# A change to a kernel

A Trainium2 kernel in raw Bass. Each change is traced through the code before it is run; then its result is given, and at the end why.

## The inputs

From the reference program:

~~~python
kernel_name = 'mk_decoder_postln_d1_seqx_r4_51a430'
~~~

The reference program's inputs, by name, type and shape:

~~~text
x: float32 [4, 1024, 256]
ctx_1024: float32 [4, 154, 256]
L0_attn_W_in: float32 [1024, 256]
L0_attn_conv_w: float32 [512, 1, 4]
L0_attn_conv_b: float32 [512]
L0_attn_W_x: float32 [33, 512]
L0_attn_A_log: float32 [512, 16]
L0_attn_D_param: float32 [512]
L0_attn_W_dt: float32 [512, 1]
L0_attn_b_dt: float32 [512]
L0_attn_W_out: float32 [256, 512]
L0_xattn_Wq: float32 [256, 16, 16]
L0_xattn_Wk: float32 [256, 16, 16]
L0_xattn_Wv: float32 [256, 16, 16]
L0_xattn_bq: float32 [16, 16]
L0_xattn_bk: float32 [16, 16]
L0_xattn_bv: float32 [16, 16]
L0_xattn_Wo: float32 [16, 16, 256]
L0_xattn_bo: float32 [256]
L0_ffn_gate_W: float32 [256, 4]
L0_ffn_gate_b: float32 [4]
L0_ffn_W1: float32 [4, 256, 256]
L0_ffn_b1: float32 [4, 256]
L0_ffn_g1: float32 [4, 256]
L0_ffn_be1: float32 [4, 256]
L0_ffn_W2: float32 [4, 256, 256]
L0_ffn_b2: float32 [4, 256]
L0_ffn_g2: float32 [4, 256]
L0_ffn_be2: float32 [4, 256]
~~~

## The kernel

This version passes the check below. Parts that the changes do not touch are left out, as marked.

~~~python
import concourse.bass as bass
from concourse import mybir
from contextlib import ExitStack
import numpy as np
F32 = mybir.dt.float32
BF16 = mybir.dt.bfloat16
ALU = mybir.AluOpType
ACT = mybir.ActivationFunctionType
AX = mybir.AxisListType
P = 128
BATCH, L, DM = 4, 1024, 256
DI, NS, TAPS = 512, 16, 4
CT = DI // P
KT = DM // P
HALF = 512
TT = L // P
# ... lines 17 to 19 left out
NCH = BATCH * CPB
CTT = TC // P
# ... lines 22 to 28 left out
NL = L // HALF
NH, HD, S = 16, 16, 154
BLK = 32
HG = P // BLK
G = NH // HG
SM = P
SR = S - SM
E = 4
TG = 4
def mamba_block(nc, x, xT, w_in, cw, w_x, w_out, par, ident_sb, ident, sel_bc, sel_p, c_dram, x1, ahead, s_ahead):
    with ExitStack() as ctx:
        def sb(name, shape, dt=F32):
            return ctx.enter_context(nc.sbuf_tensor(name, shape, dt))
        def sem(name):
            return ctx.enter_context(nc.semaphore(name))
# ... lines 44 to 74 left out
        mean = sb("mean", [P, CTT])
        var = sb("var", [P, CTT])
        lnv = sb("lnv", [P, CTT])
        rstd = sb("rstd", [P, CTT])
# ... lines 79 to 83 left out
        def bank(name, n=1):
            return ctx.enter_context(nc.psum_tensor(name, [P, n * HALF], F32))
# ... lines 86 to 129 left out
        s_r = sem("s_r")
# ... lines 131 to 135 left out
        def at(i, per, more=0):
# ... lines 137 to 146 left out
        def tokens(i, more=0, count=TC):
# ... lines 148 to 216 left out
        def _(pe):
            def conv(k, j):
                q, first = k[1] % 2, k[1] % CPB == 0
                if j == 0:
                    pe.wait_ge(s_xT[q], loads(k))
                    if not is_first(k):
                        pe.wait_ge(s_abs, at(k, 2 * CT, 0))
                        pe.wait_ge(s_r, at(k, CTT, 0))
# ... lines 225 to 257 left out
            def y_back(k, t):
                if t == 0:
                    more = k[0] is not None or k[1] + 2 < NCH
                    pe.wait_ge(s_y, at(k, 16, 48))
                    pe.wait_ge(s_abs, at(k, 2 * CT, 6 * CT) if more else 2 * CT * NCH)
                    if not more:
                        pe.wait_ge(s_r, at(k, CTT, 2 * CTT))
# ... lines 265 to 269 left out
            def out_tile(k, t):
                if t == 0:
                    pe.wait_ge(s_yc, at(k, CTT, CTT))
                else:
                    pe.wait_ge(s_r, at(k, CTT, 2 * CTT + t))
# ... lines 275 to 304 left out
            def turn(i, prepare, finish, settle):
                k, last = shift(i, 1), shift(i, -1)
                work = []
# ... lines 308 to 326 left out
            pe.sem_inc(s_r, 2 * CTT)
# ... lines 328 to 349 left out
        def _(act):
            def take_conv(k, h):
# ... lines 352 to 354 left out
                for e in range(2):
                    j = 2 * h + e
                    nc.scalar.activation(xs[:, k[1] % 2, j, :], w_ps[:, e * TC:(e + 1) * TC], ACT.Identity,
                                         bias=col("conv_b", j)).then_inc(s_xc, 1)
# ... lines 359 to 379 left out
            def terms(k, j):
                if j == 0:
                    act.wait_ge(s_step, at(k, 1, 1))
                nc.scalar.activation(dt_sb[:, k[1] % 2, j, :], w_ps[:, 0:TC], ACT.Abs,
                                     scale=col("W_dt", j), bias=col("b_dt", j)).then_inc(s_abs, 1)
                nc.scalar.activation(relu[:, j, :], w_ps[:, 0:TC], ACT.Relu,
                                     scale=col("W_dt", j), bias=col("b_dt", j)).then_inc(s_abs, 1)
            def softplus(k):
# ... lines 388 to 391 left out
                nc.scalar.activation(d, d, ACT.Ln, bias=1.0).then_inc(s_sp, 1)
# ... lines 393 to 395 left out
            def take_sum(k, t):
                act.wait_ge(s_out, at(k, CTT, t + 1))
                nc.scalar.activation(res[:, k[1] % 2, t, :], w_ps[:, 0:DM], ACT.Copy).then_inc(s_r, 1)
            def normalise(k):
                act.wait_ge(s_nw, at(k, 7, 7))
                for t in range(CTT):
                    tile = res[:, k[1] % 2, t, :]
                    nc.scalar.activation(tile, tile, ACT.Identity, scale=rstd[:, t:t + 1],
                                         bias=shift_sb[:, t:t + 1]).then_inc(s_norm, 1)
            def guess(k):
                act.wait_ge(s_nw, at(k, 7, 1))
                nc.scalar.activation(lnv[:, :], var[:, :], ACT.Ln).then_inc(s_ln, 1)
                act.wait_ge(s_ln, at(k, 2, 1))
                nc.scalar.activation(rstd[:, :], lnv[:, :], ACT.Exp, scale=-0.5).then_inc(s_ln, 1)
# ... lines 410 to 420 left out
            def turn(i, prepare, finish, settle):
                k, last, old = shift(i, 1), shift(i, -1), shift(i, -2)
                work = []
# ... lines 424 to 467 left out
        def _(pool):
# ... lines 469 to 472 left out
            def make_u(k):
                q = k[1] % 2
                pool.wait_ge(s_dt, at(k, 1, 1))
                nc.gpsimd.tensor_tensor(u_sb[:, q, :, :], dt_sb[:, q, :, :], xs[:, q, :, :], ALU.mult).then_inc(s_u, 1)
# ... lines 477 to 485 left out
            def variance(k):
                pool.wait_ge(s_norm, at(k, CTT, CTT))
                pool.wait_ge(s_st, at(k, CTT, CTT))
                nc.gpsimd.tensor_tensor(mean[:, :], stats[:, :, 1], stats[:, :, 4], ALU.add).then_inc(s_mv, 1)
# ... lines 490 to 492 left out
                nc.gpsimd.tensor_tensor(newt[:, :], newt[:, :], half, ALU.mult).then_inc(s_mv, 1)
                nc.gpsimd.tensor_tensor(mean[:, :], mean[:, :], minus_half, ALU.mult).then_inc(s_mv, 1)
                nc.gpsimd.tensor_tensor(var[:, :], var[:, :], per_dm, ALU.mult).then_inc(s_mv, 1)
                pool.wait_ge(s_mv, at(k, 8, 6))
                nc.gpsimd.tensor_tensor(newt[:, :], newt[:, :], newt[:, :], ALU.mult).then_inc(s_mv, 1)
# ... lines 498 to 500 left out
            def newton(k):
                pool.wait_ge(s_ln, at(k, 2, 2))
                nc.gpsimd.tensor_tensor(newt[:, :], rstd[:, :], rstd[:, :], ALU.mult).then_inc(s_nw, 1)
                pool.wait_ge(s_nw, at(k, 7, 2))
                nc.gpsimd.tensor_tensor(newt[:, :], newt[:, :], var[:, :], ALU.mult).then_inc(s_nw, 1)
                pool.wait_ge(s_nw, at(k, 7, 3))
                nc.gpsimd.tensor_tensor(newt[:, :], newt[:, :], half, ALU.mult).then_inc(s_nw, 1)
                pool.wait_ge(s_nw, at(k, 7, 4))
                nc.gpsimd.tensor_tensor(newt[:, :], one_half, newt[:, :], ALU.subtract).then_inc(s_nw, 1)
                pool.wait_ge(s_nw, at(k, 7, 5))
                nc.gpsimd.tensor_tensor(rstd[:, :], rstd[:, :], newt[:, :], ALU.mult).then_inc(s_nw, 1)
                pool.wait_ge(s_nw, at(k, 7, 6))
                nc.gpsimd.tensor_tensor(shift_sb[:, :], mean[:, :], rstd[:, :], ALU.mult).then_inc(s_nw, 1)
            def turn(i, prepare, finish, settle):
                k, old, q = shift(i, 1), shift(i, -2), i[1] % 2
                work = []
# ... lines 517 to 521 left out
                for n in range(NS):
# ... lines 523 to 526 left out
                    nc.gpsimd.tensor_tensor(state_c[:, n % RING, :, :], state[:, n % RING, :, :],
                                            c_bc[:, q, n, :].unsqueeze(1).to_broadcast([P, CT, TC]),
                                            ALU.mult).then_inc(s_sc, 1)
# ... lines 530 to 534 left out
            half, one_half, per_dm, eps, minus_half = (coef[:, c, :] for c in range(5))
# ... lines 536 to 548 left out
        def _(dve):
            def take_y(k):
# ... lines 551 to 555 left out
                nc.vector.tensor_tensor(yg[:, :, :], y_ps[:, :].rearrange("p (t n) -> p t n", t=CTT), gate[:, q, :, :],
                                        ALU.mult).then_inc(s_y, 16)
            def moments(k, t):
                q = k[1] % 2
                dve.wait_ge(s_r, at(k, CTT, 2 * CTT + t + 1))
                nc.vector.bn_stats(stats[:, t, :], res[:, q, t, :]).then_inc(s_st, 1)
            def make_bu(i, n, h):
# ... lines 563 to 568 left out
                nc.vector.tensor_tensor(bu_ps[m % 3][:, :].rearrange("p (j n) -> p j n", j=2),
                                        u_sb[:, i[1] % 2, 2 * h:2 * h + 2, :],
                                        b_ps[n % 2][:, 0:TC].unsqueeze(1).to_broadcast([P, 2, TC]),
                                        ALU.mult).then_inc(s_bu, 1)
            def scans(i, n, h):
# ... lines 574 to 579 left out
                for e in range(2):
                    j = 2 * h + e
                    dve.wait_ge(s_decay, at(i, NS * CT, n * CT + j + 1))
                    nc.vector.tensor_tensor_scan(state[:, n % RING, j, :], decay[:, n % RING, j, :],
                                                 bu_ps[m % 3][:, e * TC:(e + 1) * TC],
                                                 carry[:, n, j:j + 1] if c else 0.0, ALU.mult, ALU.add).then_inc(s_scan, 1)
# ... lines 586 to 597 left out
            def turn(i, prepare, finish, settle):
                last, old = shift(i, -1), shift(i, -2)
                work = []
# ... lines 601 to 613 left out
            for tap in range(TAPS - 1, -1, -1):
                nc.vector.tensor_tensor(w_conv[:, tap, :, :], w_conv_raw[:, :, :],
                                        cw_sb[:, tap, :].unsqueeze(1).to_broadcast([P, KT, DI]), ALU.mult).then_inc(s_wc, 1)
            dve.wait_ge(s_par, 1)
            nc.vector.tensor_scalar(negA[:, :], negA[:, :], -1.0, None, ALU.mult).then_inc(s_par, 1)
            dve.wait_ge(s_const, 5 * 16)
            for j in range(CT):
                nc.vector.tensor_scalar(diag_D[:, j, :], ident_sb[:, :], col("D", j), None, ALU.mult).then_inc(s_par, 1)
# ... lines 622 to 629 left out
def attn_ffn_block(nc, x1, ctxT, ident_sb, w, ahead, s_ahead, g2, be2, bias_rows, before, out):
    U = G * NL
    NT = TT // TG
    with ExitStack() as ctx:
        def sb(name, shape, dt=F32):
            return ctx.enter_context(nc.sbuf_tensor(name, shape, dt))
        def sem(name):
            return ctx.enter_context(nc.semaphore(name))
        wq_sb, wk_sb, wv_sb, wo_sb, w1_sb, w2_sb = (w[n] for n in ("wq", "wk", "wv", "wo", "w1", "w2"))
# ... lines 639 to 646 left out
        x1T = sb("x1T_sb", [P, KT, L])
        xT = sb("xT2_sb", [P, KT, L])
        ctx_sb = sb("ctx_sb", [P, KT, S])
        qT = sb("qT", [P, G, L])
# ... lines 651 to 654 left out
        big = sb("big", [P, 2, TG, E * DM])
# ... lines 656 to 664 left out
        mean = sb("mean2", [P, TG * E])
        var = sb("var2", [P, TG * E])
        lnv = sb("lnv2", [P, TG * E])
        rstd = sb("rstd2", [P, TG * E])
# ... lines 669 to 677 left out
        scale2 = sb("scale2", [P, TG * E])
        shift2 = sb("shift2", [P, TG * E])
        ps = ctx.enter_context(nc.psum_tensor("ps", [P, 8, HALF], F32))
# ... lines 681 to 688 left out
        s_xtc = sem("a_xtc")
# ... lines 690 to 692 left out
        s_kvc = sem("a_kvc")
        s_q = sem("a_q")
        s_qc = sem("a_qc")
        s_s1 = sem("a_s1")
        s_max = sem("a_max")
# ... lines 698 to 707 left out
        s_r = sem("a_r")
# ... lines 709 to 718 left out
        s_n1 = sem("a_n1")
# ... lines 720 to 723 left out
        s_n2 = sem("a_n2")
        s_shift = sem("a_shift")
# ... lines 726 to 732 left out
        TRB = KT * NL
        NORMS = 1 + 2 * NT
        STB = TG * E
        NWB, LNB, NMB, MVB = 5 * NORMS, 2 * NORMS, 6 * NORMS, STB * NORMS
        KVB, GDB, ACB = 2 + 2 * HG, 12, TT * (E + 1)
        RB = TT * G // 2
        HB = RB // 2
# ... lines 740 to 745 stand in the diff
                turn(b, True, True)
            turn(BATCH - 1, False, True)
        def rounds():
            return [("max", r) for r in range(HB)] + [("neg", 0)] + [("max", r) for r in range(HB, RB)] + [("neg", 1)]
        @block.sync
        def _(sp):
            def load_x1(b, dst, ready):
# ... lines 753 to 757 left out
            sp.dma_start(big[0:3 * BLK, 1, 0:2, :], bias_rows.rearrange("q (a n) -> q a n", a=2)).then_inc(s_brow, 16)
# ... lines 759 to 765 left out
            def turn(b, more, tail):
                if more:
                    sp.wait_ge(s_xt, b * TRB + TRB)
# ... lines 769 to 771 left out
                    sp.wait_ge(s_r, b * TT + TT)
# ... lines 773 to 779 left out
        def _(pe):
            def transposes(src, bank, done):
                for u in range(NL * KT):
                    half, k = u // KT, u % KT
                    for i in range(TG):
                        last = nc.tensor.transpose(ps[:, bank + u, i * P:(i + 1) * P],
                                                   src[:, half * TG + i, k * P:(k + 1) * P], ident_sb[:, :])
                    last.then_inc(done, 1)
            def keys_values(b, bank):
                pe.wait_ge(s_ctx, b * 16 + 16)
                for g in range(G):
                    for k in range(KT):
                        last = nc.tensor.matmul(ps[:, bank + g // 2, (g % 2) * 256:(g % 2) * 256 + S],
                                                wk_sb[:, k, g * P:(g + 1) * P], ctx_sb[:, k, :],
                                                start=k == 0, stop=k == KT - 1)
                last.then_inc(s_kv, 1)
                for k in range(KT):
                    last = nc.tensor.matmul(ps[:, bank + 2, :], ctx_sb[:, k, 0:SM], wv_sb[:, k, :],
                                            start=k == 0, stop=k == KT - 1)
                last.then_inc(s_kv, 1)
                for j in range(HG):
                    for k in range(KT):
                        last = nc.tensor.matmul(
                            ps[BLK * j:BLK * j + SR, bank + 3, 0:P].rearrange("p (g c) -> p g c", c=BLK),
                            ctx_sb[:, k, SM:S],
# ... lines 805 to 825 stand in the diff
                    pe.wait_ge(s_max, b * RB + r - free)
                if r == HB:
                    pe.wait_ge(s_qm, b * NL + 1)
                t, pair = r // 2, 2 * (r % 2)
                for m in range(2):
                    for j in range(HG):
                        rows = slice(BLK * j, BLK * (j + 1))
                        last = nc.tensor.matmul(ps[:, base + j, m * S:(m + 1) * S], qT[rows, pair + m, t * P:(t + 1) * P],
                                                kT[rows, pair + m, :], start=True, stop=True)
                last.then_inc(s_s1, 1)
            def round_neg(b, half, base):
                pe.wait_ge(s_max, b * RB + HB * (half + 1))
                for g in range(G):
                    for i in range(TG):
                        last = nc.tensor.transpose(ps[:, base + g, i * P:(i + 1) * P], neg[:, i * G + g, :], ident_sb[:, :])
                last.then_inc(s_mt, 1)
            def one_round(b, what, base=4, free=0):
                kind, r = what
                if kind == "max":
                    round_max(b, r, base, free)
                else:
                    round_neg(b, r, base)
            def maxima(b):
                for what in rounds():
                    one_round(b, what, base=4 * (what[1] % 2) if what[0] == "max" else 4, free=1)
            def turn(b, more, tail):
                def scores(u):
                    g, half = u // NL, u % NL
                    tokens = slice(half * HALF, (half + 1) * HALF)
                    if u == 0:
                        pe.wait_ge(s_qm, b * NL + NL)
                        if tail:
                            pe.wait_ge(s_l2c, b * TT)
                    else:
                        pe.wait_ge(s_exp, b * 3 * U + 3 * (u - 1) + 2)
# ... lines 861 to 864 left out
                    if u:
                        pe.wait_ge(s_exp, b * 3 * U + 3 * u)
                    nc.tensor.matmul(ps[:, 4, :], kTr[:, g, :], qT[:, g, tokens], start=True, stop=True).then_inc(s_s2, 1)
                def values(u):
                    g = u // NL
                    pe.wait_ge(s_exp, b * 3 * U + 3 * u + 3)
                    if u >= 2:
                        pe.wait_ge(s_raw, b * U + u - 1)
# ... lines 873 to 879 left out
                def sums(u):
                    pe.wait_ge(s_raw, b * U + u + 1)
                    if u:
                        pe.wait_ge(s_lnd, b * 2 * U + 2 * u - 1)
                    nc.tensor.matmul(ps[:, 7, :], swap_sb[:, :], raw[:, u % 2, :], start=True, stop=True).then_inc(s_den, 1)
                def project(t, groups):
                    for g in groups:
                        last = nc.tensor.matmul(ps[:, t % 4, 0:DM], oT[:, g, t * P:(t + 1) * P], wo_sb[:, g, :],
                                                start=g == 0, stop=g == G - 1)
                    if g == G - 1:
                        last.then_inc(s_proj, 1)
                for u in range(U + 2):
                    if u < U:
                        scores(u)
                    if 1 <= u <= U:
                        values(u - 1)
                    if u == U + 1:
                        pe.wait_ge(s_o, b * U + U - 2)
                        project(0, range(G - 1))
                    if u >= 2:
                        sums(u - 2)
                for t in range(1, TG):
                    project(t, range(G - 1))
                pe.wait_ge(s_o, b * U + U - 1)
                for t in range(TG):
                    project(t, [G - 1])
                pe.wait_ge(s_o, b * U + U)
# ... lines 907 to 916 stand in the diff
                            last = nc.tensor.matmul(ps[:, 7, HALF - TT * E + t * E:HALF - TT * E + (t + 1) * E],
                                                    xT[:, k, t * P:(t + 1) * P], gw_sb[:, k, :],
                                                    start=k == 0, stop=k == KT - 1)
                    last.then_inc(s_gate, 1)
                pe.wait_ge(s_x2, b * TT + TT)
# ... lines 922 to 930 stand in the diff
                    for h in range(2):
                        dst = ps[:, 2 * (t % 2) + h, :]
                        nc.tensor.matmul(dst, ones3_sb[:, :], brow[:, h * HALF:(h + 1) * HALF], start=True, stop=False)
                        for k in range(KT):
                            last = nc.tensor.matmul(dst, xT[:, k, t * P:(t + 1) * P], w1_sb[:, k, h * HALF:(h + 1) * HALF],
                                                    start=False, stop=k == KT - 1)
                        if h == 1:
# ... lines 938 to 944 stand in the diff
                if more:
                    pe.wait_ge(s_qm, (b + 1) * NL + NL)
                for n in range(NT):
                    pe.wait_ge(s_n1, b * TT + TG * (n + 1))
                    def turn_tiles(c):
                        m = n * E * KT + c
                        if m >= 3:
                            pe.wait_ge(s_hc, b * NT * E * KT + m - 2)
                        for i in range(TG):
                            last = nc.tensor.transpose(ps[:, 4 + m % 3, i * P:(i + 1) * P],
                                                       big[:, n, i, c * P:(c + 1) * P], ident_sb[:, :])
# ... lines 956 to 958 left out
                    for i in range(TG):
# ... lines 960 to 964 left out
                        for e in range(E):
                            dst = ps[:, 2 * (t % 2) + e // 2, (e % 2) * DM:(e % 2 + 1) * DM]
                            if i == 0:
                                pe.wait_ge(s_hc, b * NT * E * KT + E * KT * n + KT * (e + 1))
                            if e % 2 == 0:
                                nc.tensor.matmul(ps[:, 2 * (t % 2) + e // 2, :], ones3_sb[:, :],
                                                 brow[:, E * DM + e * DM:E * DM + (e + 2) * DM],
                                                 start=True, stop=False, skip_group_check=True)
                            for k in range(KT):
                                last = nc.tensor.matmul(dst, hT[:, e * KT + k, i * P:(i + 1) * P],
                                                        w2_sb[:, e * KT + k, :], start=False, stop=k == KT - 1,
                                                        skip_group_check=True)
                            if i == 0 and e + 2 < E:
                                for k in range(KT):
                                    turn_tiles((e + 2) * KT + k)
                        last.then_inc(s_l2, 1)
# ... lines 981 to 987 stand in the diff
            pe.wait_ge(s_split, 6)
            turns(pe, turn)
        @block.scalar
        def _(act):
            def copy_transposed(b, dst, bank, ready, done):
                for u in range(NL * KT):
                    half, k = u // KT, u % KT
                    act.wait_ge(ready, b * TRB + u + 1)
# ... lines 996 to 1004 stand in the diff
                act.wait_ge(s_nw, b * NWB + (5 * n + 1))
# ... lines 1006 to 1017 stand in the diff
            def turn(b, more, tail):
                def exps(u):
                    if u >= 2:
                        act.wait_ge(s_pv, b * U + u - 1)
                    for i in range(2):
                        act.wait_ge(s_s2, b * 3 * U + 3 * u + i + 1)
                        nc.scalar.activation(pT[:, HG * (u % 2) + 2 * i:HG * (u % 2) + 2 * i + 2, :],
                                             ps[:, 2 * i:2 * i + 2, :], ACT.Exp).then_inc(s_exp, 1)
                    act.wait_ge(s_s2, b * 3 * U + 3 * u + 3)
                    nc.scalar.activation(pT_rem[:, u % 2, :], ps[:, 4, :], ACT.Exp).then_inc(s_exp, 1)
                def inverse(u):
                    act.wait_ge(s_den, b * U + u + 1)
                    if u >= 2:
                        act.wait_ge(s_o, b * U + u - 1)
                    nc.scalar.activation(lnd[:, u % 2, :], ps[:, 7, :], ACT.Ln).then_inc(s_lnd, 1)
                    act.wait_ge(s_lnd, b * 2 * U + 2 * u + 1)
                    nc.scalar.activation(lnd[:, u % 2, :], lnd[:, u % 2, :], ACT.Exp, scale=-1.0).then_inc(s_lnd, 1)
                cols0 = 2 * TT if tail else TT
                for u in range(U + 2):
                    if u < U:
                        exps(u)
                    if u >= 2:
                        inverse(u - 2)
# ... lines 1041 to 1053 stand in the diff
                for t in range(TT):
                    act.wait_ge(s_l1, b * TT + t + 1)
                    nc.scalar.activation(big[:, t // TG, t % TG, :].rearrange("p (a n) -> p a n", a=2),
                                         ps[:, 2 * (t % 2):2 * (t % 2) + 2, :], ACT.Copy).then_inc(s_l1c, 1)
                    if t == 1:
                        act.wait_ge(s_gd, b * GDB + 5)
                        nc.scalar.activation(wgt[:, :, :], wgt[:, :, :], ACT.Exp).then_inc(s_ge, 1)
                    if t == TG:
                        guess(b, 1)
                guess(b, 2)
                for n in range(NT):
                    for c in range(E * KT):
                        m = n * E * KT + c
                        act.wait_ge(s_h, b * NT * E * KT + m + 1)
                        if n:
                            act.wait_ge(s_l2, b * TT + TG * n)
                        nc.scalar.activation(hT[:, c, :], ps[:, 4 + m % 3, :], ACT.Relu, scale=lnp_sb[:, c:c + 1],
                                             bias=lnp_sb[:, E * KT + c:E * KT + c + 1]).then_inc(s_hc, 1)
                    for i in range(TG):
                        t = n * TG + i
# ... lines 1074 to 1085 stand in the diff
            nc.scalar.mul(bqk_sb[:, 0:G], bqk_sb[:, 0:G], HD ** -0.5).then_inc(s_prep, 1)
            copy_transposed(0, x1T, 4, s_xt, s_xtc)
            act.wait_ge(s_prep, 4)
            for u in range(U):
                query(0, u)
            act.wait_ge(s_const, LOADS * 16)
            turns(act, turn)
        @block.gpsimd
        def _(pool):
# ... lines 1095 to 1098 left out
            def turn(b, more, tail):
                for t in range(TT if more else TT - TG + SHARED):
                    tile = big[:, t // TG, t % TG, :]
                    pool.wait_ge(s_n2, b * TT + t + 1)
                    nc.gpsimd.tensor_tensor(tile, tile, g2_sb[:, :], ALU.mult).then_inc(s_gm, 1)
                    pool.wait_ge(s_gm, b * TT + t + 1)
                    pool.wait_ge(s_acc, b * ACB + ACB)
                    for e in range(E):
                        nc.gpsimd.tensor_tensor(acc[:, t, :], acc[:, t, :], tile[:, e * DM:(e + 1) * DM],
# ... lines 1108 to 1111 left out
        def _(dve):
            def aggregate(b, n, count=STB):
# ... lines 1114 to 1120 left out
                nc.vector.tensor_tensor(w, w, w, ALU.mult).then_inc(s_mv, 1)
                dve.wait_ge(s_mv, at + 3)
                nc.vector.tensor_scalar(v, v, 1.0 / DM, LN_EPS, ALU.mult, ALU.add).then_inc(s_mv, 1)
                nc.vector.tensor_scalar(m, m, 0.5, None, ALU.mult).then_inc(s_mv, 1)
# ... lines 1125 to 1127 left out
            def newton(b, n, cols=STB):
                at = b * NWB + 5 * n
                v, r, w = var[:, 0:cols], rstd[:, 0:cols], newt[:, 0:cols]
                dve.wait_ge(s_ln, b * LNB + (2 * n + 2))
                nc.vector.tensor_tensor(w, r, r, ALU.mult).then_inc(s_nw, 1)
                dve.wait_ge(s_nw, at + 2)
                nc.vector.tensor_tensor(w, w, v, ALU.mult).then_inc(s_nw, 1)
                dve.wait_ge(s_nw, at + 3)
                nc.vector.tensor_scalar(w, w, -0.5, 1.5, ALU.mult, ALU.add).then_inc(s_nw, 1)
                dve.wait_ge(s_nw, at + 4)
                nc.vector.tensor_tensor(r, r, w, ALU.mult).then_inc(s_nw, 1)
                dve.wait_ge(s_nw, at + 5)
            def keys_values(b, bank):
                dve.wait_ge(s_kv, b * 3 + 3)
                keys = ps[:, bank:bank + 2, :].rearrange("p a (g n) -> p (a g) n", n=256)
                nc.vector.tensor_tensor(kT[:, :, :], keys[:, :, 0:S], bqk_sb[:, G:2 * G].unsqueeze(2).to_broadcast([P, G, S]),
                                        ALU.add).then_inc(s_kvc, 1)
                dve.wait_ge(s_kvc, b * KVB + 1)
                for j in range(HG):
                    rows = slice(BLK * j, BLK * (j + 1))
                    nc.vector.tensor_copy(kTr[rows, :, BLK * j:BLK * j + SR], kT[rows, :, SM:S]).then_inc(s_kvc, 1)
                nc.vector.tensor_tensor(v_sb[:, :, :].rearrange("p h c -> p (h c)"), ps[:, bank + 2, :], bv_sb[:, :],
                                        ALU.add).then_inc(s_kvc, 1)
                for j in range(HG):
                    rows = slice(BLK * j, BLK * j + SR)
                    nc.vector.tensor_tensor(
                        v_rem[rows, :, BLK * j:BLK * (j + 1)], ps[rows, bank + 3, 0:P].rearrange("p (g c) -> p g c", c=BLK),
                        bv_sb[rows, :].rearrange("p (g j c) -> p g j c", j=HG, c=BLK)[:, :, j, :],
                        ALU.add).then_inc(s_kvc, 1)
            def round_max(b, r, base):
                u = (r % HB) * 2
                dve.wait_ge(s_s1, b * RB + r + 1)
                nc.vector.tensor_reduce(neg[:, u:u + 2, :].rearrange("p m (j c) -> p j m c", c=BLK)[:, :, :, HD],
                                        ps[:, base:base + HG, 0:2 * S].rearrange("p j (m n) -> p j m n", n=S),
                                        AX.X, ALU.max).then_inc(s_max, 1)
            def round_neg(b, half, base):
                q = qT[:, :, half * HALF:(half + 1) * HALF]
                dve.wait_ge(s_mt, b * NL + half + 1)
                nc.vector.tensor_tensor(q, q, ps[:, base:base + G, :], ALU.subtract).then_inc(s_qm, 1)
            def one_round(b, what, base=4):
                kind, r = what
                if kind == "max":
                    round_max(b, r, base)
                else:
                    round_neg(b, r, base)
            def maxima(b):
                for what in rounds():
                    one_round(b, what, base=4 * (what[1] % 2) if what[0] == "max" else 4)
            def measure(b, n, i, ready):
                dve.wait_ge(ready, b * TT + (TG * n + i + 1))
# ... lines 1178 to 1199 stand in the diff
            def final(b, c):
                for t in range(TT):
                    nc.vector.tensor_scalar(acc[:, t, :], acc[:, t, :], mean[:, c + t:c + t + 1],
                                            rstd[:, c + t:c + t + 1], ALU.subtract, ALU.mult).then_inc(s_fin, 1)
            def gate_scores(b):
                dve.wait_ge(s_gate, b + 1)
                nc.vector.tensor_tensor(sc[:, :, :], ps[:, 7, HALF - TT * E:HALF].rearrange("p (t e) -> p t e", e=E),
                                        gb_sb[:, :].unsqueeze(1).to_broadcast([P, TT, E]), ALU.add).then_inc(s_gd, 1)
            def gate_ranks(b):
# ... lines 1209 to 1221 left out
                nc.vector.tensor_tensor(flat2, flat2, before_sb[:, :].unsqueeze(1).to_broadcast([P, TT, E * E]),
                                        ALU.mult).then_inc(s_gd, 1)
# ... lines 1224 to 1229 left out
            def gate_weights(b):
# ... lines 1231 to 1233 left out
                nc.vector.scalar_tensor_tensor(out=wgt[:, :, :], in0=rank[:, :, :], scalar=1.5, in1=wgt[:, :, :],
                                               op0=ALU.is_lt, op1=ALU.mult).then_inc(s_gd, 1)
# ... lines 1236 to 1240 left out
                nc.vector.tensor_tensor(wgt[:, :, :], wgt[:, :, :], wsum[:, :].unsqueeze(2).to_broadcast([P, TT, E]),
                                        ALU.mult).then_inc(s_gd, 1)
            def turn(b, more, tail):
                def take(u):
                    dve.wait_ge(s_pv, b * U + u + 1)
                    if u >= 2:
                        dve.wait_ge(s_o, b * U + u - 1)
                    nc.vector.tensor_copy(raw[:, u % 2, :], ps[:, 5 + u % 2, :]).then_inc(s_raw, 1)
                def divide(u):
                    g, half = u // NL, u % NL
                    dve.wait_ge(s_lnd, b * 2 * U + 2 * u + 2)
                    nc.vector.tensor_tensor(oT[:, g, half * HALF:(half + 1) * HALF], raw[:, u % 2, :], lnd[:, u % 2, :],
                                            ALU.mult).then_inc(s_o, 1)
                for u in range(U + 2):
                    if tail and u == 0:
                        for i in range(TG):
# ... lines 1257 to 1263 stand in the diff
                        take(u)
                cols = 2 * TT if tail else TT
                dve.wait_ge(s_x, b * 16 + 16)
                for t in range(TT):
                    dve.wait_ge(s_proj, b * TT + t + 1)
                    nc.vector.tensor_tensor(xt[:, t, :], xa[:, t, :], ps[:, t % 4, 0:DM], ALU.add).then_inc(s_r, 1)
                    dve.wait_ge(s_r, b * TT + t + 1)
                    nc.vector.bn_stats(stats[:, t, :], xt[:, t, :]).then_inc(s_st, 1)
                    if tail:
                        final_stats(b - 1, t, TT + t)
                aggregate(b, 0, cols)
                newton(b, 0, cols)
                for t in range(TT):
# ... lines 1277 to 1334 stand in the diff
                    i = t % TG
                    for e in range(E):
                        tile, c = big[:, NT - 1, i, e * DM:(e + 1) * DM], i * E + e
                        nc.vector.tensor_scalar(tile, tile, mean[:, c:c + 1], scale2[:, c:c + 1],
                                                ALU.subtract, ALU.mult).then_inc(s_tail, 1)
                    dve.wait_ge(s_tail, (t - pooled) * (E + 1) + E)
                    tile = big[:, NT - 1, i, :]
                    nc.vector.tensor_tensor(tile, tile, g2_sb[:, :], ALU.mult).then_inc(s_tail, 1)
                for e in range(E):
                    dve.wait_ge(s_tail, left * (E + 1 + e))
                    for t in range(pooled, TT):
                        nc.vector.tensor_tensor(acc[:, t, :], acc[:, t, :], big[:, NT - 1, t % TG, e * DM:(e + 1) * DM],
# ... lines 1347 to 1353 left out
                newton(b, NORMS, TT)
# ... lines 1355 to 1415 left out
    before = np.tri(E, k=-1, dtype=np.float32).reshape(E * E)
# ... lines 1417 to 1468 left out
~~~

## The check

Each version is built for the chip and then run in the instruction-level simulator with its race detector on. The run must end, and the outputs must be finite and agree with the reference within bounds. A version can fail by a data race, a semaphore race, a deadlock, NaN or inf, wrong values, a read of memory that it has not written, or a refusal by the build. The simulator fills memory that was never written with NaN and refuses most reads of bytes that still belong to an earlier tile.

## Change 1, to the kernel above

~~~diff
--- before.py
+++ after.py
@@ -740,6 +740,8 @@
         block = ctx.enter_context(nc.Block())
         LOADS = 3
         SHARED = 1
+        EARLY = G
+        SKIP = 2
         def turns(eng, turn):
             turn(0, True, False)
             with eng.Fori(1, BATCH - 1) as b:
@@ -805,21 +807,20 @@
                             wv_sb[:, k, :].rearrange("p (g j c) -> p g j c", j=HG, c=BLK)[:, :, j, :],
                             start=k == 0, stop=k == KT - 1)
                 last.then_inc(s_kv, 1)
-            def queries(b):
+            def context(b):
                 pe.wait_ge(s_stage, b * 16 + 16)
                 transposes(stage, 4, s_xt)
-                for u in range(U):
-                    g, half = u // NL, u % NL
-                    if u == 0:
-                        pe.wait_ge(s_xtc, b * TRB + TRB)
-                    elif u >= 4:
-                        pe.wait_ge(s_qc, b * U + u - 3)
-                    for k in range(KT):
-                        last = nc.tensor.matmul(ps[:, 4 + u % 4, :], wq_sb[:, k, g * P:(g + 1) * P],
-                                                x1T[:, k, half * HALF:(half + 1) * HALF],
-                                                start=k == 0, stop=k == KT - 1)
-                    last.then_inc(s_q, 1)
-            def round_max(b, r, base, free, after=None):
+            def query(b, half, g):
+                v = half * G + g
+                if v == 0:
+                    pe.wait_ge(s_xtc, b * TRB + TRB)
+                elif v >= G:
+                    pe.wait_ge(s_qc, b * U + v - G + 1)
+                for k in range(KT):
+                    last = nc.tensor.matmul(ps[:, 4 + g, :], wq_sb[:, k, g * P:(g + 1) * P],
+                                            x1T[:, k, half * HALF:(half + 1) * HALF], start=k == 0, stop=k == KT - 1)
+                last.then_inc(s_q, 1)
+            def round_max(b, r, base, free):
                 if r == 0:
                     pe.wait_ge(s_kvc, b * KVB + KVB)
                 if r > free:
@@ -907,10 +908,17 @@
                 for t in range(TG, TT):
                     pe.wait_ge(s_r, b * TT + t - 3)
                     project(t, range(G))
+                work = rounds() if more else []
                 if more:
-                    queries(b + 1)
-                    pe.wait_ge(s_qc, (b + 1) * U + U)
-                    keys_values(b + 1, 4)
+                    context(b + 1)
+                    pe.wait_ge(s_r, b * TT + TT)
+                    keys_values(b + 1, 0)
+                    for g in range(G):
+                        query(b + 1, 0, g)
+                    for g in range(G):
+                        query(b + 1, 1, g)
+                        one_round(b + 1, work.pop(0), base=0)
+                    pe.wait_ge(s_max, (b + 1) * RB + EARLY)
                 def gate():
                     for t in range(TT):
                         for k in range(KT):
@@ -922,9 +930,8 @@
                 transposes(xt, 0, s_yt)
                 pe.wait_ge(s_ytc, b * TRB + TRB)
                 if more:
-                    pe.wait_ge(s_kvc, (b + 1) * KVB + KVB)
+                    pe.wait_ge(s_qc, (b + 1) * U + U)
                 gate()
-                work = rounds() if more else []
                 for t in range(TT):
                     if t >= 2:
                         pe.wait_ge(s_l1c, b * TT + t - 1)
@@ -938,7 +945,7 @@
                             last.then_inc(s_l1, 1)
                         if t == 0 and h == 0:
                             pe.wait_ge(s_gd, b * GDB + 1)
-                        if work:
+                        if work and 2 * t + h >= SKIP:
                             one_round(b + 1, work.pop(0))
                 for what in work:
                     one_round(b + 1, what)
@@ -981,7 +988,10 @@
             pe.wait_ge(s_ahead, len(ahead) * 16)
             pe.wait_ge(s_prep, 4)
             keys_values(0, 0)
-            queries(0)
+            context(0)
+            for half in range(NL):
+                for g in range(G):
+                    query(0, half, g)
             pe.wait_ge(s_qc, U)
             maxima(0)
             pe.wait_ge(s_const, LOADS * 16)
@@ -996,9 +1006,9 @@
                     nc.scalar.activation(dst[:, k, half * HALF:(half + 1) * HALF], ps[:, bank + u, :],
                                          ACT.Copy).then_inc(done, 1)
             def query(b, u):
-                g, half = u // NL, u % NL
+                half, g = u // G, u % G
                 act.wait_ge(s_q, b * U + u + 1)
-                nc.scalar.activation(qT[:, g, half * HALF:(half + 1) * HALF], ps[:, 4 + u % 4, :], ACT.Identity,
+                nc.scalar.activation(qT[:, g, half * HALF:(half + 1) * HALF], ps[:, 4 + g, :], ACT.Identity,
                                      scale=HD ** -0.5, bias=bqk_sb[:, g:g + 1]).then_inc(s_qc, 1)
             def guess(b, n, count=2 * TT):
                 cols = count if n in (0, NORMS) else STB
@@ -1006,12 +1016,12 @@
                 nc.scalar.activation(lnv[:, 0:cols], var[:, 0:cols], ACT.Ln).then_inc(s_ln, 1)
                 act.wait_ge(s_ln, b * LNB + (2 * n + 1))
                 nc.scalar.activation(rstd[:, 0:cols], lnv[:, 0:cols], ACT.Exp, scale=-0.5).then_inc(s_ln, 1)
-            def tail_tile(b, i, pairs):
+            def weigh_tile(b, n, i, pairs):
                 if i == 0 and 0 in pairs:
-                    act.wait_ge(s_shift, b + 1)
+                    act.wait_ge(s_shift, b * NT + (n + 1))
                 for e in pairs:
                     c = i * E + e
-                    tile = big[:, NT - 1, i, e * DM:(e + 1) * DM]
+                    tile = big[:, n, i, e * DM:(e + 1) * DM]
                     last = nc.scalar.activation(tile, tile, ACT.Identity, scale=scale2[:, c:c + 1], bias=shift2[:, c:c + 1])
                 if E - 1 in pairs:
                     last.then_inc(s_n2, 1)
@@ -1041,13 +1051,12 @@
                     if tail and u == 1:
                         guess(b, -1)
                     if tail and u >= 2:
-                        tail_tile(b - 1, (u - 2) // 2, (0, 1) if u % 2 == 0 else (2, 3))
+                        weigh_tile(b - 1, NT - 1, (u - 2) // 2, (0, 1) if u % 2 == 0 else (2, 3))
                 if more:
                     copy_transposed(b + 1, x1T, 4, s_xt, s_xtc)
+                    guess(b, 0, cols0)
                     for u in range(U):
                         query(b + 1, u)
-                        if u == 1:
-                            guess(b, 0, cols0)
                 else:
                     guess(b, 0, cols0)
                 copy_transposed(b, xT, 0, s_yt, s_ytc)
@@ -1074,12 +1083,15 @@
                         act.wait_ge(s_l2, b * TT + t + 1)
                         nc.scalar.activation(big[:, n, i, :].rearrange("p (a n) -> p a n", a=2),
                                              ps[:, 2 * (t % 2):2 * (t % 2) + 2, :], ACT.Copy).then_inc(s_l2c, 1)
-                        if t == TG + 1:
+                        if t == TG:
                             guess(b, 3)
+                        if t > TG:
+                            weigh_tile(b, 0, t - TG - 1, range(E))
+                weigh_tile(b, 0, TG - 1, range(E))
                 if not more:
                     guess(b, 4)
                     for i in range(SHARED):
-                        tail_tile(b, i, range(E))
+                        weigh_tile(b, NT - 1, i, range(E))
                     guess(b, 5, TT)
             act.wait_ge(s_ahead, len(ahead) * 16)
             nc.scalar.preload_act_table_set("natural_log_exp_and_others")
@@ -1178,22 +1190,22 @@
                 for e in range(E):
                     nc.vector.bn_stats(stats[:, i * E + e, :], big[:, n, i, e * DM:(e + 1) * DM]).then_inc(s_st, 1)
             def weigh(b, n):
+                newton(b, 1 + NT + n)
+                if n:
+                    dve.wait_ge(s_n2, b * TT + TG * n)
                 nc.vector.tensor_tensor(scale2[:, :], rstd[:, :],
                                         wgt[:, TG * n:TG * (n + 1), :].rearrange("p t e -> p (t e)"),
                                         ALU.mult).then_inc(s_scale, 1)
                 dve.wait_ge(s_scale, b * NT + (n + 1))
-            def normalise(n, i, scales, done):
+                nc.vector.scalar_tensor_tensor(out=shift2[:, :], in0=mean[:, :], scalar=-1.0, in1=scale2[:, :],
+                                               op0=ALU.mult, op1=ALU.mult).then_inc(s_shift, 1)
+            def normalise(n, i):
                 for e in range(E):
                     c = i * E + e
                     tile = big[:, n, i, e * DM:(e + 1) * DM]
-                    last = nc.vector.tensor_scalar(tile, tile, mean[:, c:c + 1], scales[:, c:c + 1],
+                    last = nc.vector.tensor_scalar(tile, tile, mean[:, c:c + 1], rstd[:, c:c + 1],
                                                    ALU.subtract, ALU.mult)
-                last.then_inc(done, 1)
-            def weigh_last(b):
-                newton(b, 2 * NT)
-                weigh(b, NT - 1)
-                nc.vector.scalar_tensor_tensor(out=shift2[:, :], in0=mean[:, :], scalar=-1.0, in1=scale2[:, :],
-                                               op0=ALU.mult, op1=ALU.mult).then_inc(s_shift, 1)
+                last.then_inc(s_n1, 1)
             def final_stats(b, t, c):
                 dve.wait_ge(s_sum, b * TT * E + E * (t + 1))
                 nc.vector.bn_stats(stats[:, c, :], acc[:, t, :]).then_inc(s_st, 1)
@@ -1257,7 +1269,7 @@
                             measure(b - 1, NT - 1, i, s_l2c)
                         aggregate(b, -1)
                     if tail and u == 2:
-                        weigh_last(b - 1)
+                        weigh(b - 1, NT - 1)
                     if u >= 2:
                         divide(u - 2)
                     if u < U:
@@ -1277,58 +1289,61 @@
                     nc.vector.tensor_scalar(xt[:, t, :], xt[:, t, :], mean[:, t:t + 1], rstd[:, t:t + 1],
                                             ALU.subtract, ALU.mult).then_inc(s_x2, 1)
                 if more:
-                    keys_values(b + 1, 4)
+                    keys_values(b + 1, 0)
                 if tail:
                     final(b - 1, TT)
+                work = rounds() if more else []
+                for r in range(EARLY if more else 0):
+                    one_round(b + 1, work.pop(0), base=0)
                 gate_scores(b)
-                work = rounds() if more else []
-                def advance():
-                    if work:
+                def advance(slot):
+                    if work and slot >= SKIP:
                         one_round(b + 1, work.pop(0))
                 for t in range(TT):
-                    advance()
+                    advance(2 * t)
                     if t:
                         measure(b, (t - 1) // TG, (t - 1) % TG, s_l1c)
                     if t == TG:
                         aggregate(b, 1)
                     if t == 1:
                         gate_ranks(b)
-                    advance()
+                    advance(2 * t + 1)
                     if t == 2:
                         gate_weights(b)
                     if t == TG:
                         newton(b, 1)
                     if t >= TG:
-                        normalise(0, t - TG, rstd, s_n1)
+                        normalise(0, t - TG)
                 while work:
-                    advance()
+                    advance(2 * TT)
                 measure(b, 1, TG - 1, s_l1c)
                 aggregate(b, 2)
                 newton(b, 2)
                 for i in range(TG):
-                    normalise(1, i, rstd, s_n1)
+                    normalise(1, i)
                 dve.wait_ge(s_gd, b * GDB + GDB)
                 dve.wait_ge(s_out, b * 16 + 16)
                 for t in range(TT):
                     nc.vector.tensor_scalar(acc[:, t, :], xt[:, t, :], 2.0, None, ALU.mult).then_inc(s_acc, 1)
-                for e in range(E):
+                def bias(e):
                     for t in range(TT):
                         dve.wait_ge(s_acc, b * ACB + TT * e + t + 1)
                         nc.vector.scalar_tensor_tensor(out=acc[:, t, :], in0=be2_sb[:, e * DM:(e + 1) * DM],
                                                        scalar=wgt[:, t, e:e + 1], in1=acc[:, t, :], op0=ALU.mult,
                                                        op1=ALU.add).then_inc(s_acc, 1)
+                bias(0)
                 for i in range(TG):
                     measure(b, 0, i, s_l2c)
                 aggregate(b, 1 + NT)
-                newton(b, 1 + NT)
+                bias(1)
                 weigh(b, 0)
-                for i in range(TG):
-                    normalise(0, i, scale2, s_n2)
+                bias(2)
+                bias(3)
             def last_tail(b):
                 for i in range(TG):
                     measure(b, NT - 1, i, s_l2c)
                 aggregate(b, 2 * NT)
-                weigh_last(b)
+                weigh(b, NT - 1)
                 pooled = TT - TG + SHARED
                 left = TT - pooled
                 for t in range(pooled, TT):
~~~

### Trace

1. Hunks, in order.
 - Constants: `EARLY = G` (4) and `SKIP = 2`.
 - PE: `queries` becomes `context` (banks 4-7, s_xt) and `query(b, half, g)` (bank 4+g, s_q, waits on s_xtc and s_qc). `round_max` loses an unused argument.
 - PE turn: keys and values of b+1 move to banks 0-3. Half-1 queries are interleaved with four rounds at base 0, then comes a wait on s_max.
 - PE gate: waits on s_qc instead of s_kvc. L1 rounds start at slot 2.
 - PE prologue: `context(0)` and eight queries.
 - ACT: `query` is half-major. `guess(b, 0)` goes before the queries. `tail_tile` becomes `weigh_tile(b, n, ...)` on s_shift, with new calls for n = 0.
 - DVE: `weigh` takes in newton and shift2. `normalise` always uses rstd and s_n1.
 - DVE turn: keys_values at bank 0, four early rounds, slots from 2, bias split, and the s_n2 tiles of n = 0 dropped. `last_tail` calls `weigh`.

2. Sizes: G = HG = 4, NL = 2, U = 8, TT = 8, TG = 4, NT = 2, RB = 16, HB = 8, KVB = 10, TRB = 4, NORMS = 5. `rounds()` has 18 items. Four are popped early and 14 remain. Slots 2 to 15 hold exactly 14 on PE (`2 * t + h >= SKIP`) and 14 on DVE (`slot >= SKIP`). The two sides take the same items in the same order.

3. Banks 0-3 for keys and values: can a projection still be unread there? Tiles 4 to 7 land in banks 0-3, and DVE reads each before its s_r increment. `pe.wait_ge(s_r, b * TT + TT)` precedes `keys_values(b + 1, 0)`. This closes.

4. Banks 4-7 in the queries: v = 0 waits for `s_xtc` at (b+1)*4+4, so all four transposed banks are copied. For v = 1 to 3 the same wait covers the bank. For v = 4+g the wait is `s_qc` >= (b+1)*8 + g + 1, meaning that ACT has read bank 4+g of half 0. ACT's `half, g = u // G, u % G` matches this order. The PSUM side closes.

5. Rounds at base 0 against keys in banks 0-3: round 0 waits for `s_kvc` at (b+1)*10+10, so DVE has evacuated them all. Rounds 1 to 3 wait for `s_max` at (b+1)*16 + r, so the previous reduce has finished with the banks. This closes.

6. What does each early round read from qT, and is it written? `round_max` takes `t, pair = r // 2, 2 * (r % 2)` and reads `qT[rows, pair + m, t * P:(t + 1) * P]` for m = 0 and 1. By rounds:
 - r = 0 reads groups 0 and 1, tokens 0-127.
 - r = 1 reads groups 2 and 3, tokens 0-127.
 - r = 2 reads groups 0 and 1, tokens 128-255.
 - r = 3 reads groups 2 and 3, tokens 128-255.

 ACT writes `qT[:, g, half * HALF:...]` in query u = g for half 0, with s_qc rising to (b+1)*8 + g + 1 on completion. Group 1 therefore needs +2, and group 3 needs +4.

7. What PE has waited for, writing s_qc relative to (b+1)*8:
 - g = 0: `query(b + 1, 1, 0)` has v = 4 and waits for +1, then round 0 runs. Group 1 needs +2.
 - g = 1: v = 5 waits for +2, then round 1 reads groups 2 and 3, which need +3 and +4.
 - g = 2: +3 covers groups 0 and 1.
 - g = 3: +4 covers groups 2 and 3.

 Rounds 0 and 1 thus read parts of qT that their direct s_qc wait does not cover.

8. Does another wait supply the missing order? Round 0 also waits for s_kvc from DVE. DVE's `keys_values(b + 1, 0)` waits for s_kv, a PE count. Before it on DVE stand the normalisation of xt and `newton(b, 0, cols)`, which waits for s_ln from `guess(b, 0, cols0)`. In the new ACT code that guess stands before `for u in range(U): query(b + 1, u)`, so the s_ln increments carry nothing about any query. With `tail`, `final(b - 1, TT)` prints no wait, and final_stats waits for s_sum, which comes from Pool's work on the previous batch's tiles, weighed on ACT before these queries. Round 1 adds s_max +1 from DVE's round 0, whose only wait is s_s1, a PE count. `round_max` is printed whole: its waits are s_kvc at r = 0, s_max at r > free and s_qm at r == HB. No path leads from ACT's u = 1 completion to round 0.

9. Could engine order stand in? PE learns only that ACT's u = 0 activation completed. The u = 1 activation is a separate later instruction with its own increment. The Trainium skill's architecture page says that engines run in parallel and synchronise only through semaphores. In likely timing DVE's eight tensor_scalars and its key copies outlast four ACT copies, so the values may well be right, but nothing orders the write against the read. The old code held `pe.wait_ge(s_qc, (b + 1) * U + U)` before the rounds; the new wait on all eight queries stands after the four early rounds, before `gate()`.

10. Deadlock around the same place: PE issues `context(b + 1)`, ACT copies it, ACT's guess needs s_mv from DVE's aggregate, and that needs s_r and s_st. All projections have been issued by then. DVE goes on to keys_values, whose s_kv PE has issued without waiting for it. No cycle is seen.

11. Gate and later rounds: transposes of xt into banks 0-3 follow `pe.wait_ge(s_max, (b + 1) * RB + EARLY)`, which covers the last early reduce. Gate writes bank 7 after s_qc +8. Round 4 writes bank 7 only at slot 2, after `pe.wait_ge(s_gd, b * GDB + 1)` at t = 0. This holds.

12. Half-0 weighing on ACT: `weigh(b, 0)` raises s_shift to 2b+1, and n = 1 raises it to 2b+2. ACT waits for `b * NT + (n + 1)`, which agrees. scale2 is rewritten for n = 1 after `s_n2` >= 8b+4, and for the next batch after final_stats has waited on Pool sums that rest on all s_n2. ACT issues guess(b, 3) at t = 4, and its first s_shift wait is at t = 5. DVE's path to `weigh(b, 0)` needs s_l2c only up to tile 3, so there is no cycle. In the tail, guess(b, -1) is (b-1, 4), matching newton(b-1, 1+NT+1).

13. Bias split: bias(e) waits on s_acc at 8e+t+1, and the instructions placed between do not touch acc or s_acc. The order of increments is kept, and Pool still waits for all 40.

14. Prologue: all eight queries are followed by `pe.wait_ge(s_qc, U)` before `maxima(0)`, so batch 0 is ordered. The fault enters with the first turn that has `more`, at `turn(0, True, False)`.

15. Weighing: the new bank, count and s_shift uses hold. The fault is the read of qT group 1 by round 0 with s_qc known only to +1, and likewise groups 2 and 3 by round 1 at +2. These pairs are unordered by any semaphore on every schedule, so a race detector that follows semaphores should report a data race on qT between ACT's query write and PE's round matmul. Correct values in practice would not remove that report.

Verdict before the run: it fails with a data race (chance of passing: 8 in 100).

### Result

The version failed with a data race.

~~~text
RaceCondition: Single-core race (core 0)
READ(qT) without proper synchronization with prior op WRITE(qT) which is Activation instruction #1802, but this READ is only synchronized with Activation instructions through #1801.
Prior Instruction I-10886 : ACT Activation wait:S[a_q]>=10 out=[dt.float32@qT_set+1024:[[4096, 128], [1, 512]]] in=[dt.float32@ps_set+2560:[[4096, 128], [1, 512]], dt.float32@bqk_sb_set+1:[[8, 128], [1, 1]], 0.25, 0] func=ActivationFunctionType.Identity  update:S[a_qc]++1
Current Instruction I-9003 :  PE Matmult out=[dt.float32@ps_set+154:[[4096, 128], [1, 154]]] in=[dt.float32@kT_set+154:[[616, 32], [1, 154]], dt.float32@qT_set+1024:[[4096, 32], [1, 128]]] start_tensor_calc=True stop_tensor_calc=True tile_size=(32, 128) tile_position=(0, 0) 
~~~

## Trying a fix

Step 7 found this: Activation #1802 (I-10886, S[a_q]>=10, so u = 1 of batch 1) writes qT+1024, which I-9003 reads, while PE knows only #1801. PE needs s_qc at +2 before round 0 and +4 before round 1; a wait between query and round keeps the interleaving.

~~~diff
--- before.py
+++ after.py
@@ -918,4 +918,5 @@
                     for g in range(G):
                         query(b + 1, 1, g)
+                        pe.wait_ge(s_qc, (b + 1) * U + min(G, 2 * g + 2))
                         one_round(b + 1, work.pop(0), base=0)
                     pe.wait_ge(s_max, (b + 1) * RB + EARLY)
~~~

The new waits are +2, +4, +4 and +4, which cover every qT group that rounds 0 to 3 read. ACT reaches +4 from half-0 queries that PE has already issued, so no cycle arises. Later increments of s_qc follow the counted ones on ACT. The remaining risk is a second fault that this race hid, likely in the moved keys or in the weighing of half 0; the printed waits there appear to hold. Chance of passing: 85 in 100.

The patched version passed the check.

The run confirms that waits at +2 and then +4 clear the report and uncover no second fault; the patched version was not run on a chip. The patch cures the race, since each wait counts the activations that write the groups read. The early rounds stay interleaved. PE now waits for +4 before round 1, so `query(b + 1, 1, 2)` goes out after that, although its own wait is +3. The +4 was not tested alone.

## Why change 1 failed

The rule comes from the Trainium skill's architecture page: engines order only through semaphores, and unsynchronised access is a real hazard. Before the change `pe.wait_ge(s_qc, (b + 1) * U + U)` stood ahead of all rounds and protected the same `round_max` lines. A chip could read stale queries.

The trace in hindsight. Steps 6 to 9 decided it. One detail is false: step 10 says that `guess` needs `s_mv`, but its printed wait is `act.wait_ge(s_nw, b * NWB + (5 * n + 1))`. `newton` raises four of the five `s_nw` counts per norm, and its first wait on `s_nw`, which follows its first increment, is for `at + 2`, so the first count must come before it, evidently from DVE's `aggregate`, part of which is left out. The conclusion of step 10 does not change. The second exposed read, round 1 on groups 2 and 3, is not in the message and was not run alone; the patched version adds the +4 wait for it. The pass fits steps 10 to 13, which found the other moves sound. Step 10 leaned on the body of `aggregate`, and step 12 on Pool's sums, parts of which are left out.

To carry over. When consumers are interleaved with producers that reuse buffers, recount each consumer's own operands: a wait that frees bank 4+g proves `qT` written only up to group g, while a round reads two groups that may lie beyond it.
